# A change to a kernel

A Trainium2 kernel in raw Bass. Each change is traced through the code before it is run; then its result is given, and at the end why.

## The inputs

From the reference program:

~~~python
kernel_name = 'mk_conv_seq_d4_conv_nchw256_r4_36d872'
~~~

The reference program's inputs, by name, type and shape:

~~~text
x: float32 [4, 64, 16, 16]
L0_conv_Wq: float32 [32, 64]
L0_conv_bq: float32 [32]
L0_conv_Wk: float32 [32, 64]
L0_conv_bk: float32 [32]
L0_conv_Wv: float32 [64, 64]
L0_conv_bv: float32 [64]
L1_conv_Wf: float32 [8, 64]
L1_conv_bf: float32 [8]
L1_conv_Wg: float32 [8, 64]
L1_conv_bg: float32 [8]
L1_conv_Wh: float32 [64, 64]
L1_conv_bh: float32 [64]
L1_conv_gamma: float32 [1]
L2_conv_Wq: float32 [64, 64]
L2_conv_Wk: float32 [64, 64]
L2_conv_Wv: float32 [64, 64]
L2_conv_gamma: float32 [1]
L3_conv_gn_w: float32 [64]
L3_conv_gn_b: float32 [64]
L3_conv_qkv_w: float32 [192, 64]
L3_conv_qkv_b: float32 [192]
L3_conv_proj_w: float32 [64, 64]
L3_conv_proj_b: float32 [64]
L3_conv_gproj_w: float32 [64, 64]
L3_conv_gproj_b: float32 [64]
~~~

## The kernel

This version passes the check below. Parts that the changes do not touch are left out, as marked.

~~~python
from contextlib import ExitStack
import numpy as np
import concourse.bass as bass
from concourse import mybir
B, C, N = 4, 64, 256
PAIRS = 2
P = 128
HALF = N // 2
HID0 = 32
HID1 = 8
HEADS, HD = 8, 8
GROUP = 2
# ... lines 13 to 15 left out
QUAD = 32
MAXROW = KINDS3 * HD
HPG = P // QUAD
EPS = 1e-5
VALUES0 = 4
GROUPS = [
    [("w0", P), ("cols", 16)],
    [("ident", P), ("w1", P), ("wv1", P), ("vb1", P)],
    [("nq2", P), ("nk2", P), ("wv2", P), ("gavg", P)],
    [("wq3", P), ("wk3", P), ("wv3", P), ("wg3", P), ("wp3", P)],
    [("wv0", P)],
]
COLS = ["b0", "b1", "bv0", "gamma1", "gamma2", "bq3", "bk3", "ones_rows",
        "gn_w", "gn_b", "proj_b", "gproj_b", "minus_ones_rows", "bv3"]
# ... lines 30 to 38 left out
def conv_attention_chain(nc: bass.Bass, x: bass.AP, pack: bass.AP, out: bass.AP):
# ... lines 40 to 44 left out
    R = range(PAIRS)
    UNITS = 4 * PAIRS
    with ExitStack() as ctx:
        def sb(name, shape, dt=f32):
            return ctx.enter_context(nc.sbuf_tensor(name, shape, dt))
        def pair_sb(name, shape, dt=f32):
            return [sb(f"{name}{p}", shape, dt) for p in R]
        def pair_sem(name):
            return [ctx.enter_context(nc.semaphore(f"{name}{p}")) for p in R]
        W = sb("W", [P, width])
        def w(name):
            a, n = where[name]
            return W[:, a:a + n]
        def col(name):
            a = where["cols"][0] + COLS.index(name)
            return W[:, a:a + 1]
        ident = w("ident")
        ident_r = sb("ident_r", [P, P], f32r)
        idle = sb("idle", [P, N], f32r)
        one_rows = sb("one_rows", [P, P])
        feature_bias = sb("feature_bias", [P, 2])
        X = pair_sb("X", [P, N])
        Qs = pair_sb("Q", [P, N])
        K0s = pair_sb("K0", [2 * HID0, N])
        A2 = sb("A2", [P, P])
        V = pair_sb("V", [P, 2, P])
        VS = pair_sb("VS", [P, 2, P])
        NM = [[sb(f"NM{p}{b}", [P, 2]) for b in range(2)] for p in R]
        SUM = pair_sb("SUM", [P, 2, 2])
        RS = pair_sb("RS", [P, 2, 2])
        RB = pair_sb("RB", [P, N])
        ATT = pair_sb("ATT", [P, N])
        E = [[sb(f"E{p}{b}", [P, 2, N]) for b in range(2)] for p in R]
# ... lines 78 to 84 stand in the diff
        KH, KL = pair_sb("KH", [P, N], f32r), pair_sb("KL", [P, N], f32r)
        sel = {k: sb(f"sel_{k}", [P, 2, HEADS, QUAD], f32r) for k in ("qh", "ql", "kh", "kl")}
        QKS = [sb(f"QKS{i}", [P, 2, N], f32r) for i in range(4)]
# ... lines 88 to 94 stand in the diff
        ON = pair_sb("ON", [P, 2, 2, C])
        OT = pair_sb("OT", [P, N])
        Y = pair_sb("Y", [P, N])
        PS = [ctx.enter_context(nc.psum_tensor(f"PS{p}", [P, 2048], f32)) for p in R]
        bank_a = [PS[p][:, 0:512] for p in R]
        bank_b = [PS[p][:, 512:1024] for p in R]
        bank_c = [PS[p][:, 1024:1536] for p in R]
        bank_d = [PS[p][:, 1536:2048] for p in R]
        s_low, s_high = PS[0][:, 0:1024], PS[1][:, 1024:2048]
# ... lines 104 to 112 stand in the diff
        prep_vector = ctx.enter_context(nc.semaphore("prep_vector"))
        ones_set = ctx.enter_context(nc.semaphore("ones_set"))
        idle_set = ctx.enter_context(nc.semaphore("idle_set"))
        prep_pool = ctx.enter_context(nc.semaphore("prep_pool"))
        q_made, k_made, v_made = pair_sem("q_made"), pair_sem("k_made"), pair_sem("v_made")
        q_out, k_out, v_out = pair_sem("q_out"), pair_sem("k_out"), pair_sem("v_out")
        a2_made = ctx.enter_context(nc.semaphore("a2_made"))
        a2_out = ctx.enter_context(nc.semaphore("a2_out"))
# ... lines 121 to 130 left out
        x_new = pair_sem("x_new")
        stat = pair_sem("stat")
        group_mean, rstd, xn_out, gfeat_made = (pair_sem(n) for n in
                                                ("group_mean", "rstd", "xn_out", "gfeat_made"))
        q_high, q_low, k_high, k_low = (pair_sem(n) for n in ("q_high", "q_low", "k_high", "k_low"))
        stacked, stack_out, scores3, maxima3, max_high, max_parts = (
            ctx.enter_context(nc.semaphore(n)) for n in
            ("stacked", "stack_out", "scores3", "maxima3", "max_high", "max_parts"))
        aug_made, aug_out, scores_t, exps3, mixed3 = (
            ctx.enter_context(nc.semaphore(n)) for n in
            ("aug_made", "aug_out", "scores_t", "exps3", "mixed3"))
# ... lines 142 to 147 stand in the diff
        y_out, stored = pair_sem("y_out"), pair_sem("stored")
        def rows_of_maxima(u):
            return AUGW[u % 2][:, :, :].rearrange("q h (j r) -> q h j r", r=QUAD)
        def t_of(u, two):
            return t_late if two == 1 and u >= 6 else t_banks
        def mix_of(u):
            if u == 6:
# ... lines 155 to 165 stand in the diff
            for p in R:
                sp.dma_start(X[p][:, :], x_pairs[p]).then_inc(x_loaded[p], 16)
            for g, (a, z) in enumerate(spans):
                if g not in (0, VALUES0):
                    sp.dma_start(W[:, a:z], pack[:, a:z]).then_inc(w_loaded[g], 16)
            for p in R:
# ... lines 172 to 178 left out
        def _(pool):
            pool.memset(one_rows[:, :], 1.0).then_inc(ones_set, 1)
            for p in R:
                pool.memset(AUGW[p][:, :, :].bitcast(f32), 0.0).then_inc(prep_pool, 1)
                pool.memset(VA[p][:, :, :, :, :], 0.0).then_inc(prep_pool, 1)
# ... lines 184 to 187 left out
            for p in R:
                pool.memset(VA[p].rearrange("t h b e r -> t (h b e) r")[:, :, HD:HD + 1], 1.0)\
                    .then_inc(prep_pool, 1)
            pool.wait_ge(w_loaded[1], 16)
            pool.tensor_copy(ident_r[:, :], ident).then_inc(prep_pool, 1)
            fold = ident.rearrange("p (b h d) -> p b h d", b=2, d=HD)
            for side, low in (("q", Q_LOW), ("k", K_LOW)):
                for kind in range(KINDS3):
                    part = side + ("l" if kind in low else "h")
# ... lines 197 to 203 stand in the diff
                rows, maxima_u = rows_of_maxima(u), NM3[u % 2][:, :, :]
                pool.wait_ge(maxima3, 2 * u + 2)
                if u >= 2:
                    pool.wait_ge(aug_made, u - 1)
                pool.tensor_copy(rows[:, :, :, MAXROW], maxima_u).then_inc(max_high, 1)
                pool.wait_ge(max_high, u + 1)
# ... lines 210 to 218 stand in the diff
        def _(pe):
            def keep_clock(n, bank):
                for _ in range(n):
                    pe.matmul(bank[:, 0:N], idle[:, 0:P], idle[:, :], start=True, stop=True)
            def halves(t, rows, half):
                return t[rows, half * HALF:(half + 1) * HALF]
# ... lines 225 to 233 stand in the diff
                                   start=True, stop=True)
                mm.then_inc(v_made[p], 1)
            def values1(p):
                if p == 0:
                    pe.wait_ge(ones_set, 1)
                for half in range(2):
                    to = bank_c[p][:, N + half * P:N + (half + 1) * P]
                    pe.matmul(to, one_rows[:, :], w("vb1"), start=True, stop=False)
                    mm = pe.matmul(to, X[p][:, half * HALF:(half + 1) * HALF], w("wv1"),
                                   start=False, stop=True)
                mm.then_inc(v_made[p], 1)
            def spread_reciprocals(layer, p):
# ... lines 246 to 248 left out
                elif layer == 2:
                    pe.wait_ge(rows_out[1 - p], 1 + p)
                for half in range(2):
                    at = p * N + half * HALF
                    for b in range(2):
                        mm = pe.matmul(bank_d[1][b * C:(b + 1) * C, at:at + HALF],
                                       RS[p][:, b, half:half + 1].broadcast_to([P, C]),
                                       ident, start=True, stop=True)
                mm.then_inc(rows_made[p], 1)
            def project(layer, p):
# ... lines 259 to 262 left out
                else:
                    if p == 0:
                        pe.wait_ge(w_loaded[layer], 16)
                    pe.wait_ge(x_new[p], layer)
# ... lines 267 to 269 left out
                pe.matmul(bank_a[p][:, 0:N], lhs, X[p][:, :], start=True, stop=True)\
                    .then_inc(q_made[p], 1)
            def query_key_product():
                pe.wait_ge(w_loaded[2], 16)
                pe.matmul(bank_d[0][:, 0:P], w("nq2"), w("nk2"), start=True, stop=True)\
                    .then_inc(a2_made, 1)
            def out_bias_product():
                pe.wait_ge(w_loaded[3], 16)
                pe.matmul(bank_d[0][:, P:P + 1], w("wp3"), col("bv3"), start=True,
                          stop=True).then_inc(out_bias_made, 1)
            def score(layer, p):
# ... lines 281 to 284 left out
                rhs = X[p] if layer == 2 else K0s[p]
                size = C if layer == 2 else QUAD
                for half in range(2):
                    for b in range(2):
                        rows = slice(b * size, (b + 1) * size)
                        bank = (bank_a, bank_b)[b][p]
                        mm = pe.matmul(bank[:, half * N:(half + 1) * N], halves(lhs, rows, half),
                                       rhs[rows, :], start=True, stop=True)
                        if half == 1:
                            mm.then_inc(scores[p], 1)
            def turn(layer, b, p):
                bank = (bank_a, bank_b)[b][p]
# ... lines 297 to 299 left out
                for m in range(2):
                    for n in range(2):
                        tp = pe.transpose(bank[:, m * N + n * HALF:m * N + (n + 1) * HALF],
                                          E[p][b][:, n, m * HALF:(m + 1) * HALF], ident)
                tp.then_inc(turned[p], 1)
            def mix(layer, p):
                pe.wait_ge(v_out[p], layer + 1)
# ... lines 307 to 310 left out
                for m in range(2):
                    for b in range(2):
                        mm = pe.matmul(bank_c[p][b * C:(b + 1) * C, 0:N],
                                       lhs[:, m, b * C:(b + 1) * C], rhs[b][:, m, :],
                                       start=(m == 0), stop=(m == 1))
# ... lines 316 to 346 stand in the diff
                        pe.wait_ge(high[p], 1)
                        pe.wait_ge(low[p], 1)
                    for part, t in (("h", hi), ("l", lo)):
                        lhs = sel[side + part][:, b, g * HPG:(g + 1) * HPG, :]
                        mm = pe.matmul(stack_bank[:, i * N:(i + 1) * N],
                                       lhs.rearrange("c h r -> c (h r)"), t[p][:, :],
                                       start=(part == "h"), stop=(part == "l"))
# ... lines 354 to 367 stand in the diff
                        at = (j % 2) * 2 * N + half * N
                        mm = pe.matmul(bank[:, at:at + N],
                                       QKS[u % 4][rows, 0, half * HALF:(half + 1) * HALF],
                                       QKS[u % 4][rows, 1, :], start=True, stop=True)
# ... lines 372 to 384 stand in the diff
                pe.wait_ge(aug_out, u + 1)
                if u == 0 and two == 0:
                    pe.wait_ge(turned_out[1], 2)
                    pe.wait_ge(turned_out1[1], 2)
                elif u == 6 and two == 1:
                    pe.wait_ge(maxima3, 2 * UNITS)
                elif u == 7:
                    pe.wait_ge(exps3, 13 + two)
                else:
                    pe.wait_ge(exps3, 2 * u + two)
                for m in range(2):
                    for j in (2 * two, 2 * two + 1):
                        rows = slice(j * QUAD, (j + 1) * QUAD)
                        at = (j % 2) * 2 * N + m * N
                        mm = pe.matmul(t_of(u, two)[:, at:at + N],
                                       QKS[u % 4][rows, 1, m * HALF:(m + 1) * HALF],
                                       QSA[u % 2][rows, :], start=True, stop=True)
                mm.then_inc(scores_t, 1)
            def mix3(u):
# ... lines 404 to 430 stand in the diff
                    pe.wait_ge(exps3, 15)
                bank = (stack_bank, turn_bank, turn_bank, turn_late)[batch]
                for g in groups:
                    for half in range(2):
                        at = (2 * g + half) * P
                        tp = pe.transpose(bank[:, at:at + P],
                                          OS[batch % 2][:, g, half * HALF:(half + 1) * HALF], ident)
# ... lines 438 to 444 stand in the diff
                for half in range(2):
                    tp = pe.transpose(bank[:, half * HALF:(half + 1) * HALF],
                                      ON[p][:, half, :, :].rearrange("q b c -> q (b c)"), ident)
                tp.then_inc(back_made, 1)
            def out3(p):
                pe.wait_ge(ot_out, p + 1)
                bank = (stack_bank, back_late)[p]
                pe.matmul(bank[:, 0:N], w("wp3"), OT[p][:, :], start=True, stop=True)\
                    .then_inc(proj_made, 1)
# ... lines 454 to 466 stand in the diff
            mix(0, 0)
            query_key_product()
            turn(0, 0, 1)
            project(1, 0)
            turn(0, 1, 1)
# ... lines 472 to 481 left out
            values(2, X[0], 0)
# ... lines 483 to 490 left out
            keep_clock(4, bank_b[0])
            turn(2, 0, 1)
            values(2, X[1], 1)
# ... lines 494 to 496 left out
            keep_clock(6, bank_b[0])
            project3(0)
            mix(2, 1)
            stack(0)
            values(3, XN[0], 0)
            score3(0, 0)
# ... lines 503 to 567 stand in the diff
            turn3(3, (0,), 4)
# ... lines 569 to 575 stand in the diff
            back3(1)
            keep_clock(3, spare_late)
            out3(1)
        @block.scalar
        def _(act):
            def queries(layer, p):
                if layer == 0 and p == 0:
                    act.wait_ge(w_loaded[0], 16)
                act.wait_ge(q_made[p], layer + 1)
                if layer < 2:
                    rows = slice(0, 2 * HID0)
                    act.activation(Qs[p][rows, :], bank_a[p][rows, 0:N], ACT.Identity,
                                   bias=col(f"b{layer}")[rows, :]).then_inc(q_out[p], 1)
                else:
                    act.activation(Qs[p][:, :], bank_a[p][:, 0:N], ACT.Copy).then_inc(q_out[p], 1)
            def product_out():
                act.wait_ge(a2_made, 1)
                act.activation(A2[:, :], bank_d[0][:, 0:P], ACT.Copy).then_inc(a2_out, 1)
            def values_copy(layer, p):
                act.wait_ge(v_made[p], layer + 1)
                act.activation(V[p][:, :, :].rearrange("t h c -> t (h c)"), bank_c[p][:, 0:N],
                               ACT.Copy).then_inc(v_out[p], 1)
            def exponents(layer, b, p):
                bank = (bank_a, bank_b)[b][p]
                act.wait_ge(maxima[p], 2 * layer + b + 1)
                for half in range(2):
                    e = act.activation(E[p][b][:, half, :], bank[:, half * N:(half + 1) * N],
                                       ACT.Exp, bias=NM[p][b][:, half:half + 1],
                                       accum_out=SUM[p][:, b, half:half + 1])
                e.then_inc(exps[p], 1)
            def reciprocals_copy(layer, p):
                act.wait_ge(rows_made[p], layer // 2 + 1)
                act.activation(RB[p][:, :], bank_d[1][:, p * N:(p + 1) * N], ACT.Copy)\
                    .then_inc(rows_out[p], 1)
            def turned_copy(layer, p):
                act.wait_ge(turned[p], 2 * (layer // 2) + 1)
                act.activation(ET[p][0][:, :, :].rearrange("m h n -> m (h n)"), bank_a[p][:, :],
# ... lines 613 to 619 stand in the diff
                act.activation(QH[p][:, :], q3_banks[p], ACT.Identity, bias=col("bq3"))\
                    .then_inc(q_high[p], 1)
            def values3(p):
# ... lines 623 to 630 stand in the diff
                if u >= 4:
                    act.wait_ge(scores_t, 2 * u - 6)
                act.activation(QKS[u % 4][:, :, :].rearrange("r i n -> r (i n)"), stack_bank[:, :],
# ... lines 634 to 652 stand in the diff
                    .then_inc(ot_out, 1)
            for g in (0, VALUES0):
                a, z = spans[g]
                act.dma_start(W[:, a:z], pack[:, a:z]).then_inc(w_loaded[g], 16)
            act.preload_act_table(ACT.Exp)
# ... lines 658 to 685 left out
            turned_copy(2, 1)
            values_copy(2, 1)
            reciprocals_copy(2, 1)
            high_parts(0)
            stack_copy(0)
# ... lines 691 to 722 stand in the diff
        def _(dve):
            dve.memset(idle[:, :].bitcast(f32), 0.0).then_inc(idle_set, 1)
            dve.wait_ge(w_loaded[0], 16)
            for i, name in enumerate(("bk3", "proj_b")):
                dve.scalar_tensor_tensor(feature_bias[:, i:i + 1], col("gproj_b"), 0.1, col(name),
                                         ALU.mult, ALU.add).then_inc(prep_vector, 1)
            def keys(layer, p):
                rows = slice(2 * HID0, 4 * HID0)
                dve.wait_ge(q_made[p], layer + 1)
                dve.tensor_scalar(K0s[p][:, :], bank_a[p][rows, 0:N], col(f"b{layer}")[rows, :],
                                  None, ALU.add).then_inc(k_out[p], 1)
            def row_maxima(layer, b, p):
                bank = (bank_a, bank_b)[b][p]
                dve.wait_ge(scores[p], 2 * layer + b + 1)
                dve.tensor_reduce(NM[p][b][:, :], bank.rearrange("r (h c) -> r h c", h=2), AX.X,
# ... lines 738 to 741 left out
            def scale_values(p):
                dve.wait_ge(v_made[p], 2)
                dve.wait_ge(recips[p], 2)
                dve.tensor_tensor(
                    VS[p].rearrange("t h (b c) -> t h b c", b=2),
                    bank_c[p][:, N:2 * N].rearrange("t (h b c) -> t h b c", h=2, b=2),
                    RS[p].rearrange("t b h -> t h b").unsqueeze(3).broadcast_to([P, 2, 2, C]),
                    ALU.mult).then_inc(v_out[p], 1)
            def turned_copy(layer, p):
                dve.wait_ge(turned[p], 2 * (layer // 2) + 2)
                dve.tensor_copy(ET[p][1][:, :, :].rearrange("m h n -> m (h n)"), bank_b[p][:, :])\
                    .then_inc(turned_out1[p], 1)
            def residual(layer, p):
                dve.wait_ge(mixed[p], layer + 1)
                if layer == 1:
                    dve.scalar_tensor_tensor(X[p][:, :], bank_c[p][:, 0:N], col("gamma1"),
                                             X[p][:, :], ALU.mult, ALU.add).then_inc(x_new[p], 1)
                    return
                dve.wait_ge(rows_out[p], layer // 2 + 1)
                dve.tensor_tensor(ATT[p][:, :], bank_c[p][:, 0:N], RB[p][:, :], ALU.mult)\
                    .then_inc(attended[p], 1)
                dve.wait_ge(attended[p], layer // 2 + 1)
                dve.scalar_tensor_tensor(X[p][:, :], ATT[p][:, :],
                                         col("bv0" if layer == 0 else "gamma2"), X[p][:, :],
                                         ALU.add if layer == 0 else ALU.mult, ALU.add)\
                    .then_inc(x_new[p], 1)
            def small(p, n, ins):
                ins.then_inc(stat[p], 1)
                dve.wait_ge(stat[p], n)
            def statistics(p):
                dve.wait_ge(x_new[p], 3)
                small(p, 1, dve.bn_stats(ST6[p][:, :], X[p][:, :]))
                small(p, 2, dve.bn_aggr(MV[p][:, :], ST6[p][:, :]))
# ... lines 775 to 790 stand in the diff
                dve.tensor_scalar(XN[p][:, :], X[p][:, :], m[:, 4:5], m[:, 5:6], ALU.mult,
                                  ALU.subtract).then_inc(xn_out[p], 1)
            def out_bias():
                dve.wait_ge(out_bias_made, 1)
                dve.wait_ge(prep_vector, 2)
                dve.tensor_tensor(feature_bias[:, 1:2], bank_d[0][:, P:P + 1],
                                  feature_bias[:, 1:2], ALU.add).then_inc(prep_vector, 1)
            def global_feature(p):
                m = GM[p]
                dve.wait_ge(gfeat_made[p], 1)
# ... lines 801 to 807 stand in the diff
                dve.wait_ge(q_high[p], 1)
                dve.scalar_tensor_tensor(QL[p][:, :], q3_banks[p], col("bq3"),
                                         QH[p][:, :].bitcast(f32), ALU.add, ALU.subtract)\
# ... lines 811 to 816 stand in the diff
            def maxima_of(u, two):
                dve.wait_ge(scores3, 2 * u + two + 1)
# ... lines 819 to 842 stand in the diff
                for_groups = slice(2 * groups[0], 2 * groups[-1] + 2)
                bank = (stack_bank, turn_bank, turn_bank, turn_late)[batch]
                src = bank.rearrange("q (x j r) -> q x j r", x=4, r=QUAD)[:, for_groups]
                dve.reciprocal(R3[batch % 2][:, for_groups, :], src[:, :, :, HD]).then_inc(recips3, 1)
                dve.wait_ge(recips3, n)
                for g in groups:
                    to = ON[p][:, :, b, g * HPG * HD:(g + 1) * HPG * HD]
                    rows = slice(2 * (g - groups[0]), 2 * (g - groups[0]) + 2)
                    d = dve.tensor_tensor(
                        to.rearrange("q h (j d) -> q h j d", d=HD), src[:, rows, :, 0:HD],
                        R3[batch % 2][:, 2 * g:2 * g + 2, :].unsqueeze(3)
                        .broadcast_to([P, 2, HPG, HD]), ALU.mult)
                d.then_inc(on_out, 1)
            def result(p):
                dve.wait_ge(proj_made, p + 1)
                dve.scalar_tensor_tensor(Y[p][:, :], (stack_bank, back_late)[p][:, 0:N],
                                         GM[p][:, 1:2], X[p][:, :], ALU.add, ALU.add)\
# ... lines 860 to 888 left out
            turned_copy(2, 0)
            row_maxima(2, 0, 1)
            row_maxima(2, 1, 1)
            residual(2, 0)
            statistics(0)
# ... lines 894 to 900 stand in the diff
            residual(2, 1)
            statistics(1)
# ... lines 903 to 918 stand in the diff
            maxima_of(4, 0)
            add_max_rows(3)
            maxima_of(4, 1)
            maxima_of(5, 0)
            add_max_rows(4)
            maxima_of(5, 1)
# ... lines 925 to 938 stand in the diff
            result(0)
            result(1)
def packed(i):
    where, _, width = places()
    pack = np.zeros((P, width), np.float32)
# ... lines 944 to 950 left out
    def column(name, v):
# ... lines 952 to 965 left out
    both("wg3", i["L3_conv_gproj_w"].T)
# ... lines 967 to 973 left out
    column("b0", np.concatenate([np.tile(i["L0_conv_bq"], 2), np.tile(i["L0_conv_bk"], 2)]))
# ... lines 975 to 978 left out
    column("bv0", np.tile(i["L0_conv_bv"], 2))
    column("gamma1", i["L1_conv_gamma"][0])
    column("gamma2", i["L2_conv_gamma"][0])
    column("bq3", np.tile(qkv_b[0:C], 2))
    column("bk3", np.tile(qkv_b[C:2 * C], 2))
    column("bv3", np.tile(qkv_b[2 * C:], 2))
    for name, v in (("gn_w", i["L3_conv_gn_w"]), ("gn_b", i["L3_conv_gn_b"]),
                    ("proj_b", i["L3_conv_proj_b"]), ("gproj_b", i["L3_conv_gproj_b"])):
        column(name, np.tile(v, 2))
    rows = np.arange(P)
    ones = (rows % QUAD == MAXROW) | (rows % QUAD == MAXROW + 1)
    column("ones_rows", ones)
    column("minus_ones_rows", -1.0 * ones)
    put("ident", np.eye(P))
    put("gavg", (rows[:, None] // GROUP == rows[None, :] // GROUP) / GROUP)
# ... lines 994 to 1005 left out
~~~

## The check

Each version is built for the chip and then run in the instruction-level simulator with its race detector on. The run must end, and the outputs must be finite and agree with the reference within bounds. A version can fail by a data race, a semaphore race, a deadlock, NaN or inf, wrong values, a read of memory that it has not written, or a refusal by the build. The simulator fills memory that was never written with NaN and refuses most reads of bytes that still belong to an earlier tile. The race detector takes semaphore waits and drains, with what follows from them, as order. Queue order serves between TensorE's matmuls and transposes, except in the row-tile case below; on another engine it does not order a compute instruction's write after an earlier compute instruction's read, whatever the distance. It also counts as data races, when nothing orders them, two engines on one PSUM bank and 32-partition quadrant, reads included; two matmuls from different row tiles of one tiling mode into one bank and quadrant; and two Pool instructions in which different Q7 cores both read or both write the same 16 partitions, the cores being counted from each operand's start partition. A wait on an engine's compute instruction covers its earlier compute instructions. Most reads of SBUF or PSUM bytes last written under another tensor's name are refused, padding included.

## Change 1, to the kernel above

~~~diff
--- before.py
+++ after.py
@@ -78,7 +78,7 @@
         ET = [[sb(f"ET{p}{b}", [P, 2, N]) for b in range(2)] for p in R]
         ST6 = pair_sb("ST6", [P, 6])
         MV = pair_sb("MV", [P, 2])
-        GM = pair_sb("GM", [P, 8])
+        GM = pair_sb("GM", [P, 9])
         half_pow = sb("half_pow", [P, 1])
         XN = pair_sb("XN", [P, N])
         QH, QL = pair_sb("QH", [P, N], f32r), pair_sb("QL", [P, N], f32r)
@@ -88,7 +88,7 @@
         QSA = [sb(f"QSA{i}", [P, N], f32r) for i in range(2)]
         NM3 = [sb(f"NM3{i}", [P, 2, HPG]) for i in range(2)]
         AUGW = [sb(f"AUGW{i}", [P, 2, P], f32r) for i in range(2)]
-        E3 = [sb(f"E3{i}", [P, HPG, 2, N]) for i in range(2)]
+        E3 = [sb(f"E3{i}", [P, HPG, 2, N]) for i in range(3)]
         VA = pair_sb("VA", [P, 2, 2, HEADS, QUAD])
         OS = [sb(f"OS{i}", [P, 2, N]) for i in range(2)]
         R3 = [sb(f"R3{i}", [P, 4, HPG]) for i in range(2)]
@@ -104,9 +104,11 @@
         t_banks, mix_bank, turn_bank = PS[1][:, 0:1024], bank_c[0], bank_a[0]
         stack_bank = bank_d[0]
         t_late = PS[1][:, 1024:2048]
-        k3_banks = [bank_b[0][:, 0:N], bank_c[1][:, 0:N]]
-        q3_banks = [bank_a[0][:, 0:N], mix_bank[:, 0:N]]
-        v3_banks = [bank_c[0][:, 0:N], bank_d[1][:, N:2 * N]]
+        row_bank = mix_bank[:, N:2 * N]
+        k3_banks = [bank_b[0][:, 0:N], stack_bank[:, 0:N]]
+        q3_banks = [bank_a[0][:, 0:N], stack_bank[:, N:2 * N]]
+        v3_bank = mix_bank[:, 0:N]
+        mean_banks = [stack_bank, mix_bank]
         turn_late, back_late, spare_late = bank_b[1], bank_c[1], bank_d[1]
         x_loaded = pair_sem("x_loaded")
         w_loaded = [ctx.enter_context(nc.semaphore(f"w_loaded{g}")) for g in range(len(GROUPS))]
@@ -142,6 +144,7 @@
         o_out, o_out_v, turned3, recips3, on_out = (
             ctx.enter_context(nc.semaphore(n))
             for n in ("o_out", "o_out_v", "turned3", "recips3", "on_out"))
+        second_norm = ctx.enter_context(nc.semaphore("second_norm"))
         out_bias_made = ctx.enter_context(nc.semaphore("out_bias_made"))
         back_made, ot_out, proj_made = (
             ctx.enter_context(nc.semaphore(n)) for n in ("back_made", "ot_out", "proj_made"))
@@ -155,11 +158,9 @@
                 return bank_b[0][:, 0:N]
             if u == 7:
                 return bank_a[1][:, 0:N]
-            return mix_bank[:, u % 2 * N:(u % 2 + 1) * N]
-        def score_banks(u, two):
-            if u == 0 and two == 1:
-                return t_banks
-            return s_low if two == 0 or u < 2 else s_high
+            return mix_bank[:, 0:N]
+        def score_bank(two):
+            return (s_low, s_high)[two]
         block = ctx.enter_context(nc.Block())
         @block.sync
         def _(sp):
@@ -197,7 +198,7 @@
                     pool.tensor_copy(sel[part][:, :, :, kind * HD:(kind + 1) * HD], fold)\
                         .then_inc(prep_pool, 1)
             def group_rstd(p):
-                pool.wait_ge(stat[p], 5)
+                pool.wait_ge(stat[p], (5, 6)[p])
                 pool.tensor_tensor(GM[p][:, 3:4], GM[p][:, 2:3], half_pow[:, :], ALU.pow)\
                     .then_inc(rstd[p], 1)
             def parts_of_maxima(u):
@@ -210,9 +211,26 @@
                 pool.tensor_tensor(rows[:, :, :, MAXROW + 1], maxima_u,
                                    rows[:, :, :, MAXROW].bitcast(f32), ALU.subtract)\
                     .then_inc(max_parts, 1)
+            def second_factors():
+                m = GM[1]
+                pool.wait_ge(rstd[1], 1)
+                pool.tensor_tensor(m[:, 4:5], m[:, 3:4], col("gn_w"), ALU.mult)\
+                    .then_inc(second_norm, 1)
+                pool.wait_ge(second_norm, 1)
+                pool.tensor_scalar(m[:, 5:6], m[:, 8:9], m[:, 4:5], col("gn_b"), ALU.mult,
+                                   ALU.subtract).then_inc(second_norm, 1)
+            def second_normalised():
+                m = GM[1]
+                pool.wait_ge(second_norm, 2)
+                pool.tensor_scalar(m[:, 6:7], MV[1][:, 0:1], m[:, 4:5], m[:, 5:6], ALU.mult,
+                                   ALU.subtract).then_inc(second_norm, 1)
+                pool.tensor_scalar(XN[1][:, :], X[1][:, :], m[:, 4:5], m[:, 5:6], ALU.mult,
+                                   ALU.subtract).then_inc(xn_out[1], 1)
             group_rstd(0)
             group_rstd(1)
+            second_factors()
             parts_of_maxima(0)
+            second_normalised()
             for u in range(1, UNITS):
                 parts_of_maxima(u)
         @block.tensor
@@ -225,9 +243,9 @@
             def values(layer, tokens, p):
                 if layer == 0:
                     pe.wait_ge(w_loaded[VALUES0], 16)
-                bank = v3_banks[p] if layer == 3 else bank_c[p][:, 0:N]
+                bank = v3_bank if layer == 3 else bank_c[p][:, 0:N]
                 if layer == 3 and p == 1:
-                    pe.wait_ge(stat[1], 10)
+                    pe.wait_ge(stat[1], 8)
                 for half in range(2):
                     mm = pe.matmul(bank[:, half * P:(half + 1) * P],
                                    tokens[:, half * HALF:(half + 1) * HALF], w(f"wv{layer}"),
@@ -316,31 +334,30 @@
                 mm.then_inc(mixed[p], 1)
             def group_means(p):
                 pe.wait_ge(stat[p], 2)
-                pe.matmul(bank_d[p][:, 0:2], w("gavg"), MV[p][:, :], start=True, stop=True)\
+                if p == 1:
+                    pe.wait_ge(v_out[0], 4)
+                pe.matmul(mean_banks[p][:, 0:2], w("gavg"), MV[p][:, :], start=True, stop=True)\
                     .then_inc(group_mean[p], 1)
             def project3(p):
                 if p == 0:
                     pe.wait_ge(w_loaded[3], 16)
-                pe.wait_ge(stat[p], 8)
-                pe.matmul(bank_d[p][:, 0:1], w("wg3"), GM[p][:, 6:7], start=True, stop=True)\
+                    pe.wait_ge(stat[0], 8)
+                else:
+                    pe.wait_ge(second_norm, 3)
+                    pe.wait_ge(stack_out, 4)
+                pe.matmul(mean_banks[p][:, 0:1], w("wg3"), GM[p][:, 6:7], start=True, stop=True)\
                     .then_inc(gfeat_made[p], 1)
                 pe.wait_ge(xn_out[p], 1)
                 pe.matmul(k3_banks[p], w("wk3"), XN[p][:, :], start=True, stop=True)\
                     .then_inc(k_made[p], 1)
-                if p == 1:
-                    pe.wait_ge(v_out[0], 4)
                 pe.matmul(q3_banks[p], w("wq3"), XN[p][:, :], start=True, stop=True)\
                     .then_inc(q_made[p], 1)
             def stack(u):
                 p, b, g = u // 4, u // 2 % 2, u % 2
                 if u == 0:
                     pe.wait_ge(prep_pool, PREPARED)
-                elif u < 3:
+                else:
                     pe.wait_ge(stack_out, u)
-                else:
-                    pe.wait_ge(aug_out, u - 2)
-                    if u == 3:
-                        keep_clock(2, stack_bank)
                 for i, side, hi, lo, high, low in ((1, "k", KH, KL, k_high, k_low),
                                                    (0, "q", QH, QL, q_high, q_low)):
                     if u % 4 == 0:
@@ -354,14 +371,11 @@
                 mm.then_inc(stacked, 1)
             def score3(u, two):
                 pe.wait_ge(stack_out, u + 1)
-                if u == 2 and two == 1:
-                    pe.wait_ge(k_low[1], 1)
-                    pe.wait_ge(v_out[1], 4)
-                elif u in (1, 2):
-                    pe.wait_ge(maxima3, 2 * u - 1 + 2 * two if u == 1 else 4)
-                elif u > 2:
+                if u > 0:
                     pe.wait_ge(maxima3, 2 * u - 1 + two)
-                bank = score_banks(u, two)
+                elif two == 1:
+                    pe.wait_ge(x_new[1], 3)
+                bank = score_bank(two)
                 for half in range(2):
                     for j in (2 * two, 2 * two + 1):
                         rows = slice(j * QUAD, j * QUAD + MAXROW)
@@ -372,13 +386,14 @@
                 mm.then_inc(scores3, 1)
             def max_rows(u):
                 pe.wait_ge(max_parts, u + 1)
-                if u + 2 < UNITS:
-                    pe.wait_ge(stack_out, u + 3)
-                else:
-                    pe.wait_ge(aug_out, u)
-                    pe.wait_ge(on_out, 1)
+                if u == 1:
+                    pe.wait_ge(stat[1], 8)
+                elif u == 2:
+                    pe.wait_ge(v_out[1], 4)
+                elif u > 2:
+                    pe.wait_ge(o_out, u - 2)
                 for half in range(2):
-                    mm = pe.matmul(stack_bank[:, half * HALF:(half + 1) * HALF],
+                    mm = pe.matmul(row_bank[:, half * HALF:(half + 1) * HALF],
                                    AUGW[u % 2][:, half, :], ident_r[:, :], start=True, stop=True)
                 mm.then_inc(aug_made, 1)
             def score_t(u, two):
@@ -404,27 +419,27 @@
                 p, b, g = u // 4, u // 2 % 2, u % 2
                 pe.wait_ge(exps3, 2 * u + 2)
                 pe.wait_ge(v_out[p], 4)
-                if u == 0:
-                    pe.wait_ge(q_low[1], 1)
-                if u in (2, 4):
-                    pe.wait_ge(o_out, u // 2)
+                if u < 6:
+                    pe.wait_ge(aug_out, u + 3)
+                if 0 < u < 6:
+                    pe.wait_ge(o_out, u)
                 if u == 6:
                     pe.wait_ge(maxima3, 2 * UNITS - 1)
                 for m in range(2):
                     for j in range(HPG):
                         mm = pe.matmul(mix_of(u)[j * QUAD:(j + 1) * QUAD, :],
-                                       VA[p][:, m, b, g * HPG + j, :], E3[u % 2][:, j, m, :],
+                                       VA[p][:, m, b, g * HPG + j, :], E3[u % 3][:, j, m, :],
                                        start=(m == 0), stop=(m == 1))
                 mm.then_inc(mixed3, 1)
             def turn3(batch, groups, n):
+                if n != 4:
+                    pe.wait_ge(o_out, (2, 4, 5, 0, 6)[n - 1])
                 if n in (3, 4):
                     pe.wait_ge(o_out_v, n - 2)
-                else:
-                    pe.wait_ge(o_out, (1, 2, 3)[n // 2])
-                if n in (2, 3, 5):
+                if n in (3, 5):
                     pe.wait_ge(on_out, n - 1)
                 if n == 1:
-                    pe.wait_ge(aug_out, 6)
+                    pe.wait_ge(stack_out, UNITS)
                 if n == 2:
                     pe.wait_ge(maxima3, 2 * UNITS - 1)
                 if n == 4:
@@ -438,7 +453,6 @@
                 tp.then_inc(turned3, 1)
             def back3(p):
                 pe.wait_ge(on_out, (2, 5)[p])
-                pe.wait_ge(aug_out, UNITS)
                 bank = (stack_bank, back_late)[p]
                 if p == 1:
                     pe.wait_ge(exps3, 2 * UNITS)
@@ -454,13 +468,13 @@
             pe.wait_ge(idle_set, 1)
             keep_clock(9, bank_d[0])
             project(0, 0)
-            keep_clock(3, bank_d[0])
             project(0, 1)
             score(0, 0)
+            keep_clock(2, bank_d[0])
             score(0, 1)
             values(0, X[0], 0)
             values(0, X[1], 1)
-            keep_clock(3, bank_d[0])
+            keep_clock(4, bank_d[0])
             turn(0, 0, 0)
             turn(0, 1, 0)
             spread_reciprocals(0, 0)
@@ -503,65 +517,62 @@
             score3(0, 1)
             stack(1)
             group_means(1)
-            keep_clock(4, bank_c[1])
+            keep_clock(4, bank_b[1])
             score3(1, 0)
             stack(2)
-            keep_clock(6, bank_c[1])
+            keep_clock(6, bank_b[1])
+            score3(1, 1)
             max_rows(0)
-            keep_clock(4, bank_c[1])
+            stack(3)
+            keep_clock(2, bank_b[1])
             score_t(0, 0)
+            score3(2, 0)
             project3(1)
-            score3(1, 1)
+            score3(2, 1)
             score_t(0, 1)
+            max_rows(1)
             values(3, XN[1], 1)
-            stack(3)
-            score3(2, 0)
-            max_rows(1)
-            pe.wait_ge(q_low[1], 1)
-            keep_clock(4, mix_bank)
             score_t(1, 0)
-            score3(2, 1)
+            score3(3, 0)
+            score3(3, 1)
+            max_rows(2)
             stack(4)
-            keep_clock(2, mix_bank)
             score_t(1, 1)
-            score3(3, 0)
             mix3(0)
-            max_rows(2)
-            score3(3, 1)
             score_t(2, 0)
-            stack(5)
             score3(4, 0)
             score3(4, 1)
+            max_rows(3)
+            stack(5)
             score_t(2, 1)
-            max_rows(3)
             mix3(1)
             score_t(3, 0)
-            stack(6)
             score3(5, 0)
             score3(5, 1)
+            max_rows(4)
+            stack(6)
             score_t(3, 1)
-            max_rows(4)
             mix3(2)
             score_t(4, 0)
-            stack(7)
             score3(6, 0)
             score3(6, 1)
+            max_rows(5)
+            stack(7)
             score_t(4, 1)
-            max_rows(5)
             mix3(3)
             score_t(5, 0)
-            turn3(0, (0, 1), 1)
             score3(7, 0)
             score3(7, 1)
+            max_rows(6)
+            turn3(0, (0, 1), 1)
             score_t(5, 1)
-            max_rows(6)
             mix3(4)
             score_t(6, 0)
-            mix3(5)
             score_t(6, 1)
             max_rows(7)
             turn3(1, (0, 1), 2)
             score_t(7, 0)
+            mix3(5)
             score_t(7, 1)
             mix3(6)
             turn3(2, (0, 1), 3)
@@ -569,7 +580,6 @@
             mix3(7)
             back3(0)
             pe.wait_ge(exps3, 2 * UNITS)
-            keep_clock(1, spare_late)
             turn3(3, (1,), 5)
             out3(0)
             keep_clock(2, spare_late)
@@ -613,7 +623,7 @@
                                ACT.Copy).then_inc(turned_out[p], 1)
             def high_parts(p):
                 act.wait_ge(k_made[p], 1)
-                act.wait_ge(stat[p], 9)
+                act.wait_ge(stat[p], (9, 7)[p])
                 act.activation(KH[p][:, :], k3_banks[p], ACT.Identity, bias=GM[p][:, 2:3])\
                     .then_inc(k_high[p], 1)
                 act.wait_ge(q_made[p], 4)
@@ -623,8 +633,10 @@
                 act.wait_ge(v_made[p], 4)
                 if p == 0:
                     act.wait_ge(prep_pool, PREPARED)
+                else:
+                    act.wait_ge(aug_out, 2)
                 act.activation(VA[p].rearrange("t h b e r -> t (h b) e r")[:, :, :, 0:HD],
-                               v3_banks[p].rearrange("t (x e d) -> t x e d", e=HEADS, d=HD),
+                               v3_bank.rearrange("t (x e d) -> t x e d", e=HEADS, d=HD),
                                ACT.Copy).then_inc(v_out[p], 1)
             def stack_copy(u):
                 act.wait_ge(stacked, u + 1)
@@ -634,19 +646,16 @@
                                ACT.Identity, bias=col("ones_rows")).then_inc(stack_out, 1)
             def exps_t(u, two):
                 act.wait_ge(scores_t, 2 * u + two + 1)
-                if u >= 2:
-                    act.wait_ge(mixed3, u - 1)
+                if u >= 3:
+                    act.wait_ge(mixed3, u - 2)
                 act.activation(
-                    E3[u % 2][:, 2 * two:2 * two + 2, :, :].rearrange("k j m q -> k (j m q)"),
+                    E3[u % 3][:, 2 * two:2 * two + 2, :, :].rearrange("k j m q -> k (j m q)"),
                     t_of(u, two)[:, :], ACT.Exp, scale=float(HD) ** -0.5).then_inc(exps3, 1)
-            def o_copy(batch):
-                act.wait_ge(mixed3, 2 * batch + 2)
-                if batch == 3:
-                    act.wait_ge(turned3, 2)
-                    act.activation(OS[1][:, 1, :], mix_of(7), ACT.Copy).then_inc(o_out, 1)
-                else:
-                    act.activation(OS[batch][:, :, :].rearrange("r g q -> r (g q)"), mix_bank[:, :],
-                                   ACT.Copy).then_inc(o_out, 1)
+            def o_copy(u):
+                act.wait_ge(mixed3, u + 1)
+                if u >= 4:
+                    act.wait_ge(turned3, u // 2 - 1)
+                act.activation(OS[u // 2 % 2][:, u % 2, :], mix_of(u), ACT.Copy).then_inc(o_out, 1)
             def ot_copy(p):
                 act.wait_ge(back_made, p + 1)
                 act.activation(OT[p][:, :], (stack_bank, back_late)[p][:, 0:N], ACT.Copy)\
@@ -691,32 +700,35 @@
             values3(0)
             stack_copy(1)
             stack_copy(2)
+            stack_copy(3)
             exps_t(0, 0)
             high_parts(1)
             exps_t(0, 1)
-            stack_copy(3)
             values3(1)
             exps_t(1, 0)
             stack_copy(4)
             exps_t(1, 1)
+            o_copy(0)
             exps_t(2, 0)
             stack_copy(5)
             exps_t(2, 1)
-            o_copy(0)
+            o_copy(1)
             exps_t(3, 0)
             stack_copy(6)
             exps_t(3, 1)
+            o_copy(2)
             exps_t(4, 0)
             stack_copy(7)
             exps_t(4, 1)
-            o_copy(1)
+            o_copy(3)
             exps_t(5, 0)
             exps_t(5, 1)
+            o_copy(4)
             exps_t(6, 0)
             exps_t(6, 1)
             exps_t(7, 0)
             exps_t(7, 1)
-            o_copy(3)
+            o_copy(7)
             ot_copy(0)
             ot_copy(1)
         @block.vector
@@ -775,16 +787,19 @@
             def group_variance(p):
                 m = GM[p]
                 dve.wait_ge(group_mean[p], 1)
-                dve.tensor_tensor(m[:, 0:1], MV[p][:, 0:1], bank_d[p][:, 0:1], ALU.subtract)\
+                if p == 1:
+                    dve.tensor_copy(m[:, 8:9], mean_banks[1][:, 0:1]).then_inc(stat[1], 1)
+                dve.tensor_tensor(m[:, 0:1], MV[p][:, 0:1], mean_banks[p][:, 0:1], ALU.subtract)\
                     .then_inc(stat[p], 1)
-                small(p, 4, dve.tensor_scalar(m[:, 7:8], bank_d[p][:, 1:2], EPS, None, ALU.add))
-                small(p, 5, dve.scalar_tensor_tensor(m[:, 2:3], m[:, 0:1], m[:, 0:1], m[:, 7:8],
+                small(p, 4 + p, dve.tensor_scalar(m[:, 7:8], mean_banks[p][:, 1:2], EPS, None,
+                                                  ALU.add))
+                small(p, 5 + p, dve.scalar_tensor_tensor(m[:, 2:3], m[:, 0:1], m[:, 0:1], m[:, 7:8],
                                                      ALU.mult, ALU.add))
-            def normalise(p):
-                m = GM[p]
+            def normalise():
+                p, m = 0, GM[0]
                 dve.wait_ge(rstd[p], 1)
                 small(p, 6, dve.tensor_tensor(m[:, 4:5], m[:, 3:4], col("gn_w"), ALU.mult))
-                small(p, 7, dve.scalar_tensor_tensor(m[:, 5:6], bank_d[p][:, 0:1], m[:, 4:5],
+                small(p, 7, dve.scalar_tensor_tensor(m[:, 5:6], mean_banks[p][:, 0:1], m[:, 4:5],
                                                      col("gn_b"), ALU.mult, ALU.subtract))
                 dve.scalar_tensor_tensor(m[:, 6:7], MV[p][:, 0:1], m[:, 4:5], m[:, 5:6],
                                          ALU.mult, ALU.subtract).then_inc(stat[p], 1)
@@ -801,7 +816,7 @@
                 if p == 0:
                     dve.wait_ge(prep_vector, 3)
                 for column, i in ((2, 0), (1, 1)):
-                    dve.scalar_tensor_tensor(m[:, column:column + 1], bank_d[p][:, 0:1], 0.1,
+                    dve.scalar_tensor_tensor(m[:, column:column + 1], mean_banks[p][:, 0:1], 0.1,
                                              feature_bias[:, i:i + 1], ALU.mult, ALU.add)\
                         .then_inc(stat[p], 1)
             def low_queries(p):
@@ -811,6 +826,8 @@
                     .then_inc(q_low[p], 1)
             def low_keys(p):
                 dve.wait_ge(k_high[p], 1)
+                if p == 1:
+                    dve.wait_ge(q_high[1], 1)
                 dve.scalar_tensor_tensor(KL[p][:, :], k3_banks[p], GM[p][:, 2:3],
                                          KH[p][:, :].bitcast(f32), ALU.add, ALU.subtract)\
                     .then_inc(k_low[p], 1)
@@ -819,24 +836,21 @@
                 if u >= 2:
                     dve.wait_ge(max_parts, u - 1)
                 to = NM3[u % 2][:, :, 2 * two:2 * two + 2].rearrange("q h j -> q j h")
-                dve.tensor_reduce(to, score_banks(u, two).rearrange("q (j h k) -> q j h k", j=2, h=2),
+                dve.tensor_reduce(to, score_bank(two).rearrange("q (j h k) -> q j h k", j=2, h=2),
                                   AX.X, ALU.max, negate=True).then_inc(maxima3, 1)
             def add_max_rows(u):
                 dve.wait_ge(aug_made, u + 1)
+                if u == 1:
+                    dve.wait_ge(v_made[1], 4)
                 if u >= 2:
                     dve.wait_ge(scores_t, 2 * u - 2)
-                dve.scalar_tensor_tensor(QSA[u % 2][:, :], stack_bank[:, 0:N], col("minus_ones_rows"),
+                dve.scalar_tensor_tensor(QSA[u % 2][:, :], row_bank, col("minus_ones_rows"),
                                          QKS[u % 4][:, 0, :].bitcast(f32), ALU.add, ALU.add)\
                     .then_inc(aug_out, 1)
-            def o_copy2():
-                dve.wait_ge(mixed3, 6)
-                dve.wait_ge(turned3, 1)
-                dve.tensor_copy(OS[0][:, :, :].rearrange("r g q -> r (g q)"), mix_bank[:, :])\
-                    .then_inc(o_out_v, 1)
-            def o_copy3():
-                dve.wait_ge(mixed3, 7)
-                dve.wait_ge(turned3, 2)
-                dve.tensor_copy(OS[1][:, 0, :], mix_of(6)).then_inc(o_out_v, 1)
+            def o_copy_v(u):
+                dve.wait_ge(mixed3, u + 1)
+                dve.wait_ge(turned3, u // 2 - 1)
+                dve.tensor_copy(OS[u // 2 % 2][:, u % 2, :], mix_of(u)).then_inc(o_out_v, 1)
             def divide3(batch, groups, n):
                 p, b = divmod(batch, 2)
                 dve.wait_ge(turned3, n)
@@ -894,7 +908,7 @@
             reciprocals(2, 1)
             group_variance(0)
             turned_copy(2, 1)
-            normalise(0)
+            normalise()
             global_feature(0)
             low_keys(0)
             low_queries(0)
@@ -903,16 +917,15 @@
             maxima_of(0, 0)
             group_variance(1)
             maxima_of(0, 1)
-            normalise(1)
+            maxima_of(1, 0)
             add_max_rows(0)
-            maxima_of(1, 0)
+            maxima_of(1, 1)
             global_feature(1)
-            maxima_of(1, 1)
+            maxima_of(2, 0)
+            maxima_of(2, 1)
+            add_max_rows(1)
             low_keys(1)
             low_queries(1)
-            add_max_rows(1)
-            maxima_of(2, 0)
-            maxima_of(2, 1)
             maxima_of(3, 0)
             add_max_rows(2)
             maxima_of(3, 1)
@@ -925,14 +938,14 @@
             maxima_of(6, 0)
             add_max_rows(5)
             maxima_of(6, 1)
-            divide3(0, (0, 1), 1)
             maxima_of(7, 0)
             add_max_rows(6)
             maxima_of(7, 1)
-            o_copy2()
+            divide3(0, (0, 1), 1)
             add_max_rows(7)
             divide3(1, (0, 1), 2)
-            o_copy3()
+            o_copy_v(5)
+            o_copy_v(6)
             divide3(2, (0, 1), 3)
             divide3(3, (0,), 4)
             divide3(3, (1,), 5)
~~~

### Trace

1. Hunks in the diff's order.
- `GM` grows to 9 columns.
- `E3` goes from 2 to 3 buffers, 8 KiB more per partition.
- `row_bank` becomes `mix_bank` columns 256:512. `k3_banks[1]` and `q3_banks[1]` move to `stack_bank` 0:256 and 256:512. `v3_bank` is `mix_bank` 0:256. `mean_banks` are `stack_bank` and `mix_bank`.
- Semaphore `second_norm` is new.
- `mix_of` uses one half. `score_bank` gives `s_low` or `s_high`.
- `group_rstd` waits for 5 or 6. Pool gains `second_factors` and `second_normalised`.
- `values`, `group_means`, `project3`, `stack`, `score3`, `max_rows`, `mix3`, `turn3` and `back3` get new waits or banks.
- The TensorE order is rewritten and the clock fillers move.
- ScalarE: `high_parts` waits for 9 or 7, `values3(1)` waits on `aug_out`, `E3[u % 3]` is used, and `o_copy` is per unit.
- VectorE: `group_variance` copies the mean, `normalise` serves pair 0 only, `low_keys(1)` waits on `q_high[1]`, `add_max_rows` reads `row_bank`, `o_copy_v` is new, and the order changes.

2. Counts on `stat[1]`. `bn_stats` gives 1, `bn_aggr` 2, the copy to `m[:, 8:9]` 3, the subtraction 4, `small(p, 4 + p, ...)` 5 and `small(p, 5 + p, ...)` 6. `group_rstd(1)` waits for 6, which matches. `global_feature(1)` gives 7 for column 2 and 8 for column 1. `high_parts(1)` reads `GM[1][:, 2:3]` after 7, which is the increment that wrote it.

3. New operands. Pool reads `m[:, 8:9]`, an SBUF column, so the Trainium skill's PSUM page, which bars GpSimd from PSUM, is respected. The copy that writes it precedes `stat` 6, and `rstd[1]` follows that. `m[:, 5:6]` waits for `second_norm` 1, and `m[:, 6:7]` and `XN[1]` wait for 2. `second_norm` reaches 3 at the column that `project3(1)` reads. `XN[1]` is guarded by `xn_out[1]`. Written and read ranges agree.

4. Does `group_means(1)` write `mix_bank` while ScalarE still reads values of pair 0? `v_out[0]` counts layers 0, 1, 2 and then `values3(0)`, so `pe.wait_ge(v_out[0], 4)` covers that read.

5. Can `max_rows(0)` touch `mix_bank` while VectorE reads the means there? `max_rows(0)` waits for `max_parts` 1. Pool reaches that after `group_rstd(1)`, whose `stat[1]` 6 comes after both bank reads. Ordered, through Pool's own sequence and its wait.

6. `project3(1)` writes `mix_bank[:, 0:1]`. The earlier reader in that bank is `add_max_rows(0)`. TensorE passes `score_t(0, 0)` first, with `pe.wait_ge(aug_out, u + 1)` = 1. The key and query products then go to `stack_bank`, and `pe.wait_ge(stack_out, 4)` covers ScalarE's read of stack 3. No overlap here.

7. `max_rows(1)` waits for `stat[1]` 8, so `global_feature(1)` has finished with `mix_bank`. `values(3, XN[1], 1)` follows on TensorE in the same bank. `add_max_rows(1)` waits for `v_made[1]` 4, so it reads after that write. `values3(1)` waits for `aug_out` 2, so the two readers are serial. `max_rows(2)` waits for `v_out[1]` 4. That chain holds.

8. Who still reads `stack_bank` when `stack(4)` writes it? Here u = 4, p = 1. The opening wait is `pe.wait_ge(stack_out, u)`, 4, already passed by `project3(1)`. The loop takes `(1, "k", KH, KL, k_high, k_low)` first. With `u % 4 == 0` it waits for `k_high[1]` 1 and `k_low[1]` 1, then writes `stack_bank[:, i * N:(i + 1) * N]`, columns 256:512. Those are exactly `q3_banks[1]`, `stack_bank[:, N:2 * N]`. Its readers are `high_parts(1)` (query half) on ScalarE and `low_queries(1)` on VectorE.

9. The ScalarE reader is covered: `low_keys(1)` now has `dve.wait_ge(q_high[1], 1)`, and `k_low[1]` follows. The VectorE reader is different. The queue holds `low_keys(1)` and then `low_queries(1)`. `k_low[1]` rises when the first completes, and the second has yet to read `q3_banks[1]`. The wait on `q_low[1]` in `stack(4)` comes only in the loop's second trip, after the key matmuls have been issued.

10. Could another TensorE wait before `stack(4)` already imply `low_queries(1)`? Going backwards:
- `max_rows(2)` waits for `max_parts` 3, which needs `maxima3` 6, that is `maxima_of(2, 1)`, ahead of `low_keys(1)` on VectorE. It also waits for `v_out[1]` 4, which gives `aug_out` 2, ahead of `low_keys(1)` too.
- `score3(3, 1)` waits for `maxima3` 6, and `score3(3, 0)` for 5.
- `score_t(1, 0)` waits for `aug_out` 2 and `exps3` 2.
- The seventh `maxima3` and the third `aug_out`, which come after `low_queries(1)`, are first waited on after `stack(4)`: `mix3(0)` asks for `aug_out` 3.
- The diff deletes both `pe.wait_ge(q_low[1], 1)` lines, the one in `mix3` and the one before `keep_clock(4, mix_bank)`.
So nothing orders the read before the write. The bytes are the same, and so is the bank in all four quadrants. The PSUM page says a TensorE write beside a VectorE access in one bank and quadrant is not arbitrated by the chip but raises a collision.

11. Is the reverse order perhaps enforced? `low_queries(1)` waits only on `q_high[1]`, which does not follow `stack(4)`. The pair is unordered in both directions. If the matmul comes first, `QL[1]` is also computed from the wrong data.

12. `E3[u % 3]`: `exps_t(3)` waits for `mixed3` 1, freeing buffer 0, and `exps_t(7)` waits for 5, freeing buffer 1 after `mix3(4)`. Correct.

13. `mix3(0)` waits for `aug_out` 3, so `add_max_rows(2)` has finished reading `row_bank`. `mix3(1)` waits for `o_out` 1 and `aug_out` 4, with `max_rows(3)` issued earlier. `max_rows(3)` waits for `o_out` 1. ScalarE and VectorE stay apart.

14. `score3(0, 1)` writes `bank_c[1]` and `bank_d[1]` after `x_new[1]` 3, past the residual's reads. For deadlock, `low_keys(1)` needs `q_high[1]`, ScalarE's `high_parts(1)` after `exps_t(0, 0)`. That needs `score_t(0, 0)`, which needs `aug_out` 1, earlier on VectorE. No cycle appears.

15. Weighing. The fault met first is the unordered pair `stack(4)` key matmul against `low_queries(1)` on `stack_bank[:, 256:512]`. It exists on every schedule as missing order, and the release by `k_low[1]` comes just as the read begins. No earlier refusal, hang or unwritten read was found. The forecast is a data race in PSUM.

Verdict before the run: it fails with a data race (chance of passing: 6 in 100).

### Result

The version failed with a data race.

~~~text
PsumBankConflict: PSUM bank conflict (core 0): Activation READ(PS0) and the earlier PE WRITE(PS0) both use PSUM bank 3, partitions 0-31, and nothing orders them: the earlier instruction is PE instruction #209 and engine Activation is only synchronized with PE instructions through #208.
Prior Instruction I-431 :  PE Matmult out=[dt.float32@PS0_set+1792:[[2048, 128], [1, 256]]] in=[dt.float32@XN1_set:[[256, 128], [1, 256]], dt.float32@W_set+1168:[[1936, 128], [1, 128]]] start_tensor_calc=True stop_tensor_calc=True tile_size=(128, 128) tile_position=(0, 0)  update:S[q_made1]++1
Current Instruction I-879 : ACT Activation wait:S[stat1]>=7 out=[dt.float32r@KH1_set:[[256, 128], [1, 256]]] in=[dt.float32@PS0_set+1536:[[2048, 128], [1, 256]], dt.float32@GM1_set+2:[[9, 128], [1, 1]], 1, 0] func=ActivationFunctionType.Identity  update:S[k_high1]++1
~~~

## Trying a fix

The earlier instruction, PE #209, is the query matmul of `project3(1)`, writing PS0 from column 1792: `stack_bank[:, N:2 * N]`. ScalarE's key read in `high_parts(1)` starts at 1536, the same bank 3. Its `k_made[1]` wait reaches only #208, the key matmul, and `stat[1]` 7 follows the still earlier feature matmul. The changed `k3_banks` and `q3_banks` lines put both halves of pair 1 in one bank. The first read can therefore be made to follow `q_made[1]` 4; pair 0 has separate banks and needs no such wait. The changed `q3_banks` line also causes step 10's separate race: `stack(4)` writes keys after `k_low[1]`, while `low_queries(1)` may still read. Waiting on `q_low[1]` before either half is written covers all pair 1 readers.

~~~diff
--- before.py
+++ after.py
@@ -359,4 +359,6 @@
                 else:
                     pe.wait_ge(stack_out, u)
+                if u == 4:
+                    pe.wait_ge(q_low[1], 1)
                 for i, side, hi, lo, high, low in ((1, "k", KH, KL, k_high, k_low),
                                                    (0, "q", QH, QL, q_high, q_low)):
@@ -624,4 +626,6 @@
             def high_parts(p):
                 act.wait_ge(k_made[p], 1)
+                if p == 1:
+                    act.wait_ge(q_made[1], 4)
                 act.wait_ge(stat[p], (9, 7)[p])
                 act.activation(KH[p][:, :], k3_banks[p], ACT.Identity, bias=GM[p][:, 2:3])\
~~~

Both pair 1 products now finish before ScalarE reads bank 3, and `stack(4)` follows both low-part reads. The query matmul needs nothing from `high_parts(1)`. `low_queries(1)` needs only work that TensorE issues before `stack(4)`, so neither wait closes a cycle. `q_made[1]` reaches 4 after layers 0 to 3. No memory is added. The remaining risk is another bank or count fault behind the first in this large reordering. Chance of passing: 86 in 100.

The patched version passed the check.

The pass confirms that the two waits together leave no reported conflict; neither hunk was run alone, and the patched version was not run on a chip. By the code they cure both faults and keep the change's bank layout. Given up are the overlap of `high_parts(1)`'s key read with the query matmul, and the chance to stack the keys of unit 4 before `low_queries(1)` ends.

## Why change 1 failed

The deciding rule is that two engines' accesses to one PSUM bank and 32-partition quadrant must be ordered, whatever the columns; it stands in the check and in the Trainium skill's PSUM page. Before the change, pair 1 had keys in `bank_c[1]` and queries in `mix_bank`, so the same early read met a different bank. Against the query matmul, the new `dve.wait_ge(q_high[1], 1)` protects only VectorE's read.

On a chip, by that page, an actual overlap raises `PSUM_COLLISION` and the colliding read can return wrong data.

The trace in hindsight. The outcome was forecast rightly, but from another cause than the one reported. Steps 8 to 10 decided it: `stack(4)` writing over `low_queries(1)`'s bank. By the code that second fault is real, though no message shows it; the patched version removes it with `pe.wait_ge(q_low[1], 1)`.

Step 6, "No overlap here", is false: the query matmul writes `stack_bank` while `high_parts(1)` may read the keys there.
Step 5, "both bank reads", is false: `group_variance(1)` makes three, the copy, the subtraction and the EPS addition, all before `stat[1]` 6.
Step 15, "The fault met first is the unordered pair `stack(4)`", is false: the check stopped at the key read of `high_parts(1)`.
Step 1 lists `back3` among the functions that "get new waits or banks", which is false: the diff only removes its `pe.wait_ge(aug_out, UNITS)`.

The pass settles the other orders for the simulator only.

To carry over. When a change moves two matmul outputs into one PSUM bank, check, where they share a 32-partition quadrant, that another engine's read of the first is ordered against the second matmul, before or after it, even at disjoint columns. Then check that the next TensorE write there is ordered after the last read of each half that is still needed.
